# A change to a kernel

A Trainium2 kernel in raw Bass. Each change is traced through the code before it is run; then its result is given, and at the end why.

## The inputs

From the reference program:

~~~python
kernel_name = 'mk_conv_seq_d2_conv_nchw1024_07f928'
~~~

The reference program's inputs, by name, type and shape:

~~~text
x: float32 [2, 1024, 32, 32]
L0_conv_log_A: float32 [32]
L0_conv_w_dt: float32 [32]
L0_conv_b_dt: float32 []
L0_conv_g_ssm: float32 [32, 32]
L0_conv_b_ssm: float32 [32, 32]
L0_conv_g_ffn: float32 [32, 32]
L0_conv_b_ffn: float32 [32, 32]
L0_conv_W1: float32 [1024, 4096]
L0_conv_bb1: float32 [4096]
L0_conv_W2: float32 [4096, 1024]
L0_conv_bb2: float32 [1024]
L1_conv_Wt: float32 [512, 1024]
L1_conv_Wp: float32 [512, 1024]
L1_conv_Wg: float32 [512, 1024]
L1_conv_Wz: float32 [1024, 512]
L1_conv_gn_w: float32 [1024]
L1_conv_gn_b: float32 [1024]
~~~

## The kernel

This version passes the check below. Parts that the changes do not touch are left out, as marked.

~~~python
import math
import concourse.bass as bass
from concourse import mybir
F32 = mybir.dt.float32
F32R = mybir.dt.float32r
ACT = mybir.ActivationFunctionType
ALU = mybir.AluOpType
AX_X = mybir.AxisListType.X
P = 128
HALF = 512
B, S, ED, HID, CP = 2, 1024, 1024, 4096, 512
D = 32
ST, KT = S // P, ED // P
JB = 4
ROUNDS = HID // P // JB
OT = CP // P
RPT = P // D
LN_EPS = 1e-5
GAMMA = 1e-4
ALPHA2 = [(2.0 * GAMMA) ** k / math.factorial(k) * math.exp(-2.0 * GAMMA) for k in range(3)]
W1_SLABS = HID // P
SLABS = 2 * W1_SLABS + 4 * OT
TILES_FF = 2 * W1_SLABS
TILES_GP = TILES_FF + 4 * OT
TILES_T = TILES_GP + 2 * OT
TILES = TILES_T + 2 * ST
ROWS_Y = 1 + ST * ROUNDS
TR_AT = 1
BC_AT = 10
BACK_AT = BC_AT + KT // 2
BACKS = 2 * (2 * ST - BACK_AT)
CONST_DMAS = 1 + 2 * RPT
ACT_NORM = ST // 2
NORMS = 2 * ST - ACT_NORM
X_ACT = ST // 2
C_GS, C_BS, C_GF, C_BF, C_B1, C_GN, C_BN = 0, 8, 16, 24, 32, 64, 72
COLS = 80
def build(nc, x, slabs, w2, cols, bb2, w_dt, log_a, b_dt, consts, spread, out):
    K = 1024
    start = -(-nc.sbuf_base // 64) * 64
    def at(name, offset, shape, dt=F32):
        return nc.alloc_sbuf_tensor_at(name, shape, dt, offset=start + offset)
    acc = [at("acc0", 0, [P, ST, ED]), at("acc1", 32 * K, [P, ST, ED])]
    act_hi = [at("act_hi0", 32 * K, [P, KT, S], F32R), at("act_hi1", 0, [P, KT, S], F32R)]
    act_lo = at("act_lo", 64 * K, [P, KT, S], F32R)
    xe = at("xe", 32 * K, [P, ST, ED])
    hs = at("hs", 64 * K, [P, KT, S])
    hid_hi = at("hid_hi", 96 * K, [P, JB, S], F32R)
    hid_lo = at("hid_lo", 112 * K, [P, JB, S], F32R)
    xn = at("xn", 96 * K, [P, ST, ED])
    gsb = at("gsb", 96 * K, [P, OT, S])
    pg = at("pg", 112 * K, [P, 2, S])
    ppg = at("ppg", 120 * K, [P, S])
    w2_hi = at("w2_hi", 128 * K, [P, JB, ED], F32R)
    w2_lo = at("w2_lo", 144 * K, [P, JB, ED], F32R)
    zsb = at("zsb", 128 * K, [P, ST, ED])
    x_land = [xe, at("x_land1", 128 * K, [P, ST, ED])]
    w1_hi = at("w1_hi", 160 * K, [P, 2, ED], F32R)
    w1_lo = at("w1_lo", 168 * K, [P, 2, ED], F32R)
    raw = at("raw", 176 * K, [P, 2, ED])
    part = at("part", 184 * K, [P, 4, HALF])
    dec = at("dec", 184 * K, [P, 2, S // 4])
    decay_hi = at("decay_hi", 186 * K, [P, S], F32R)
    decay_lo = at("decay_lo", 192 * K, [P, S], F32R)
    bb2_b = at("bb2_b", 192 * K, [P, ED])
    spread_in = at("spread_in", 128 * K, [P, KT, P])
    spread_s = at("spread_s", 196 * K, [P, KT, P], F32R)
    o = 200 * K
    const_s = at("const_s", o, [P, P + KT * D]); o += 4 * (P + KT * D)
    ones = at("ones", o, [P, P]); o += 4 * P
    dtw = at("dtw", o, [P, KT, D]); o += 4 * KT * D
    col = at("col", o, [P, COLS]); o += 4 * COLS
    wcol = at("wcol", o, [P, 8]); o += 32
    drow = at("drow", o, [P, 8]); o += 32
    st6 = at("st6", o, [P, ST, 2, 6]); o += 48 * ST
    zst = at("zst", o, [P, 2 * ST, 6]); o += 24 * 2 * ST
    mv = at("mv", o, [P, ST, 2]); o += 8 * ST
    ve = at("ve", o, [P, ST]); o += 4 * ST
    rstd = at("rstd", o, [P, ST]); o += 4 * ST
    nmr = at("nmr", o, [P, ST]); o += 4 * ST
    mhalf = at("mhalf", o, [P, 8]); o += 32
    b1g = at("b1g", o, [P, 8]); o += 32
    gsum = at("gsum", o, [P, 2 * OT]); o += 8 * OT
    psum1 = at("psum1", o, [P, 2, OT]); o += 8 * OT
    s3 = at("s3", o, [P, 8]); o += 32
# ... lines 86 to 94 left out
    A = nc.alloc_psum_tensor("A", [P, 4, HALF], F32)
    C = nc.alloc_psum_tensor("C", [P, 4, HALF], F32)
    def pair(t, i):
        return t[:, 2 * (i % 2):2 * (i % 2) + 2, :]
    def flat(ap):
        return ap.rearrange("p a c -> p (a c)")
    sem = {}
    for n in ("const_in", "slab_in0", "slab_in1", "out_done", "ones_ready", "drow_ready", "negA_ready", "dtw_ready",
              "stats", "rows_ready", "ve_ready", "rstd_ready", "norm_ready", "tr_done", "xnT_ready", "dt_done", "xr_in", "spread_in", "tables_in", "bb2_in", "fn_lo", "nmr_ready", "norm_act", "x_norm_act", "xnT_dve", "decay_zero", "decay_hi_ready", "spread_ready", "fn_hi",
              "abs_ready", "relu_ready", "exp_ready", "log_ready", "sp_ready", "decay_ready", "bc_done", "scanned",
              "back_done", "radd_done", "bb2_added", "fn_tr_done", "fn_parts", "fn_split",
              "w_hi_ready", "w_ready", "tileA", "gelu_parts", "hid_split", "tileC", "yadded",
              "x1_hi", "x1_split", "g_ready", "pg_ready", "p_used", "s3_ready", "tot_done", "coef_ready",
              "t_lin", "t_used", "y_parts", "y_split", "z_ready", "z_stats", "zmv_ready", "mu_done", "mu_ready",
              "zw_ready", "var_done", "zve_ready", "zrstd_ready", "zscale_ready", "zbias_ready", "zn_ready",
              "add_dve", "add_pool", "dve_c", "alpha_ready", "b1_ready"):
        sem[n] = nc.alloc_semaphore(n)
    x_in = [nc.alloc_semaphore(f"x_in{i}") for i in range(ST)]
    slab_in = [sem["slab_in0"], sem["slab_in1"]]
    def slab_pos(g, j):
        return 8 * g + (0, 1, 4, 6)[j]
    W2_POS = (2, 3, 5, 7)
    def load_slab(sp, b, pos, slot, src):
        if not (isinstance(pos, int) and pos + SLABS * b < 2):
            sp.wait_ge(sem["w_ready"], pos + SLABS * b - 1)
        sp.dma_start(raw[:, slot, :], src).then_inc(slab_in[slot], 16)
    with nc.Block() as block:
        def adds(b):
            on_pool = [c for c in range(ST) if c % 2 or (b + 1 < B and c == ST - 2)]
            return on_pool, [c for c in range(ST) if c not in on_pool]
        def adds_before(b, who):
            return sum(len(adds(i)[who]) for i in range(b))
        def added(b, c):
            who = 0 if c in adds(b)[0] else 1
            return ("add_pool", "add_dve")[who], adds_before(b, who) + adds(b)[who].index(c) + 1
        def xnT(b, h):
            if b:
                return "xnT_ready", 2 * KT * b - KT // 2 + h + 1
            if h < KT:
                return "xnT_ready", h + 1
            return ("xnT_dve", (h - KT) // 2 + 1) if h % 2 else ("xnT_ready", KT + (h - KT) // 2 + 1)
        @block.sync
        def _(sp):
            def load_x(b, dst, sems, tiles=range(ST)):
                for st in tiles:
                    sp.dma_start(dst[:, st, :], x[b, st * P:(st + 1) * P, :]).then_inc(sems[st % len(sems)], 16)
# ... lines 141 to 147 left out
            def load_bb2(b):
                sp.wait_ge(sem["bc_done"], KT * (b + 1))
                sp.dma_start(bb2_b[:], bb2.partition_broadcast(P)).then_inc(sem["bb2_in"], 16)
            load_bb2(0)
            for b in range(B):
# ... lines 153 to 162 left out
                for m in range(W1_SLABS + 2, W1_SLABS + 4 * OT):
                    load_slab(sp, b, m + W1_SLABS, m % 2, slabs[m])
                    x0 = 2 * (m - W1_SLABS - 3)
                    if b + 1 < B and 0 <= x0 < ST:
                        if x0 == 0:
                            sp.wait_ge(sem["tileC"], ROWS_Y * (b + 1))
# ... lines 169 to 179 left out
            sp.wait_ge(sem["out_done"], 16 * ST * B)
        def fn_cut(i):
            return (slice(None), i % KT, slice(i // KT * HALF, (i // KT + 1) * HALF))
        def fn_bank(i):
            if i < KT:
                return C[:, i % 4, :]
            i = (i - KT) % 6
            return A[:, 2 * i + 1, :] if i < 2 else C[:, i - 2, :]
        @block.gpsimd
        def _(pool):
            pool.memset(ones[:], 1.0).then_inc(sem["ones_ready"], 1)
            pool.memset(mhalf[:], -0.5).then_inc(sem["ones_ready"], 1)
            def low(b, pos, slot, hi, lo):
                pool.wait_ge(sem["w_hi_ready"], SLABS * b + pos + 1)
                nc.gpsimd.tensor_tensor(lo, raw[:, slot, :], hi.bitcast(F32), ALU.subtract).then_inc(sem["w_ready"], 1)
            def low1(b, pos, ring):
                low(b, pos, pos_slot(pos), w1_hi[:, ring, :], w1_lo[:, ring, :])
            def pos_slot(pos):
                return pos % 2
            def inv_std(n, tiles, negative_mean=False, together=1):
                for st in tiles[::together]:
                    c = slice(st, st + together)
                    pool.wait_ge(sem["stats"], n + st + together)
                    nc.gpsimd.tensor_scalar(ve[:, c], mv[:, c, 1], LN_EPS, None, ALU.add).then_inc(sem["ve_ready"], together)
                    pool.wait_ge(sem["ve_ready"], n + st + together)
                    nc.gpsimd.tensor_tensor(rstd[:, c], ve[:, c], mhalf[:, 0:together], ALU.pow)\
                        .then_inc(sem["rstd_ready"], together)
                    if negative_mean and st < ACT_NORM:
                        pool.wait_ge(sem["rstd_ready"], n + st + together)
                        for t in range(st, st + together):
                            nc.gpsimd.tensor_scalar(nmr[:, t:t + 1], mv[:, t, 0:1], rstd[:, t:t + 1], -1.0, ALU.mult, ALU.mult)\
                                .then_inc(sem["nmr_ready"], 1)
            def z_inv_std(b):
                pool.wait_ge(sem["zve_ready"], b + 1)
                nc.gpsimd.tensor_tensor(zw[:, 3:4], zw[:, 2:3], mhalf[:, 0:1], ALU.pow).then_inc(sem["zrstd_ready"], 1)
            def z_adds(b, tiles):
                for c in tiles:
                    pool.wait_ge(sem["zn_ready"], ST * b + c + 1)
                    nc.gpsimd.tensor_tensor(zsb[:, c, :], zsb[:, c, :], acc[b][:, c, :], ALU.add)\
                        .then_inc(sem["add_pool"], 1)
            def clear_decay():
                for part_of in (decay_hi, decay_lo):
                    nc.gpsimd.memset(part_of[:].bitcast(F32), 0.0).then_inc(sem["decay_zero"], 1)
            clear_decay()
            pool.wait_ge(sem["ones_ready"], 2)
            inv_std(0, range(ST), negative_mean=True)
            low1(0, 0, 0)
            low1(0, 1, 1)
            for b in range(B):
                n0 = 2 * ST * b + ST
                if b == 0:
                    inv_std(n0, range(ST), negative_mean=True)
                else:
                    on_pool = adds(b - 1)[0]
                    z_inv_std(b - 1)
                    z_adds(b - 1, on_pool[:2])
                    inv_std(n0, range(ST // 2), negative_mean=True, together=4)
                    z_adds(b - 1, on_pool[2:3])
                    inv_std(n0, range(ST // 2, ST), together=4)
                    z_adds(b - 1, on_pool[3:])
                for i in range(1, 2 * KT, 2):
                    cut = fn_cut(i)
                    pool.wait_ge(sem["fn_hi"], 2 * KT * b + i + 1)
                    nc.gpsimd.tensor_tensor(act_lo[cut], part[:, i % 4, :], act_hi[b][cut].bitcast(F32), ALU.subtract)\
                        .then_inc(sem["fn_lo"], 1)
                with pool.Fori(0, ROUNDS) as g:
                    low(b, 8 * g + 2, 0, w2_hi[:, 0, :], w2_lo[:, 0, :])
                    low(b, 8 * g + 3, 1, w2_hi[:, 1, :], w2_lo[:, 1, :])
                    low(b, 8 * g + 4, 0, w1_hi[:, 0, :], w1_lo[:, 0, :])
                    low(b, 8 * g + 5, 1, w2_hi[:, 2, :], w2_lo[:, 2, :])
                    low(b, 8 * g + 6, 0, w1_hi[:, 1, :], w1_lo[:, 1, :])
                    low(b, 8 * g + 7, 1, w2_hi[:, 3, :], w2_lo[:, 3, :])
                    low(b, 8 * g + 8, 0, w1_hi[:, 0, :], w1_lo[:, 0, :])
                    low(b, 8 * g + 9, 1, w1_hi[:, 1, :], w1_lo[:, 1, :])
                for m in range(W1_SLABS + 2, W1_SLABS + 4 * OT):
                    if b + 1 < B and W1_SLABS + 3 * OT <= m < W1_SLABS + 3 * OT + 2:
                        h = (m - W1_SLABS - 3 * OT) * ST // 2
                        inv_std(2 * ST * (b + 1), range(h, h + ST // 2))
                    if b + 1 < B and m == W1_SLABS + 4 * OT - 2:
                        pool.wait_ge(sem["y_split"], 2 * OT * (b + 1))
                        clear_decay()
                    low1(b, m + W1_SLABS, m % 2)
                if b + 1 < B:
                    low1(b + 1, 0, 0)
                    low1(b + 1, 1, 1)
            z_inv_std(B - 1)
            z_adds(B - 1, adds(B - 1)[0])
        @block.scalar
        def _(act):
            def high(b, pos, loads, slot, dst, free):
                act.wait_ge(slab_in[slot], 16 * loads)
                if free:
                    act.wait_ge(sem[free[0]], free[1])
                nc.scalar.activation(dst, raw[:, slot, :], ACT.Copy).then_inc(sem["w_hi_ready"], 1)
            def high1(b, m):
                pos = m if m < 2 else m + W1_SLABS
                last = m - 2 if m >= 2 else m + W1_SLABS + 4 * OT - 2
                done = 2 * (last + 1) if last < W1_SLABS + 3 * OT else TILES_T + 4 * (last - W1_SLABS - 3 * OT + 1)
                done += TILES * (b if m >= 2 else b - 1)
                high(b, pos, SLABS // 2 * b + pos // 2 + 1, pos % 2, w1_hi[:, m % 2, :], ("tileA", done) if done > 0 else None)
            def transposed(b, h):
                k, n = h % KT, h // KT
                act.wait_ge(sem["tr_done"], 2 * KT * b + h + 1)
                nc.scalar.activation(hs[:, k, n * HALF:(n + 1) * HALF], C[:, h % 3, :], ACT.Identity,
                                     bias=col[:, C_BS + k:C_BS + k + 1], scale=col[:, C_GS + k:C_GS + k + 1])\
                    .then_inc(sem["xnT_ready"], 1)
            def z_norm(b):
                act.wait_ge(sem["zbias_ready"], b + 1)
                for c in range(ST):
                    nc.scalar.activation(zsb[:, c, :], zsb[:, c, :], ACT.Identity, bias=zbias[:, c:c + 1],
                                         scale=zscale[:, c:c + 1]).then_inc(sem["zn_ready"], 1)
            act.dma_start(drow[:, 2:3], b_dt.partition_broadcast(P)).then_inc(sem["const_in"], 16)
            for q in range(RPT):
# ... lines 293 to 308 left out
            def decays(b):
                act.wait_ge(sem["abs_ready"], b + 1)
                nc.scalar.activation(dec[:, 0, :], dec[:, 0, :], ACT.Exp).then_inc(sem["exp_ready"], 1)
                act.wait_ge(sem["exp_ready"], b + 1)
                nc.scalar.activation(dec[:, 0, :], dec[:, 0, :], ACT.Ln, bias=ones[:, 0:1]).then_inc(sem["log_ready"], 1)
                act.wait_ge(sem["sp_ready"], b + 1)
                nc.scalar.activation(dec[:, 0, :], dec[:, 1, :], ACT.Exp, scale=drow[:, 3:4])
                act.wait_ge(sem["decay_zero"], 2 * (b + 1))
                for j in range(4):
                    q = slice(j * D, (j + 1) * D)
                    nc.scalar.activation(decay_hi[q, j * S // 4:(j + 1) * S // 4], dec[q, 1, :], ACT.Exp, scale=drow[q, 3:4])\
                        .then_inc(sem["decay_hi_ready"], 1)
# ... lines 321 to 323 left out
            for b in range(B):
# ... lines 325 to 330 left out
                for i in range(2 * KT):
                    k = i % KT
                    act.wait_ge(sem["fn_tr_done"], 2 * KT * b + i + 1)
                    if i >= 4:
                        act.wait_ge(sem["fn_lo" if i % 2 else "fn_split"], KT * b + (i - 4) // 2 + 1)
                    nc.scalar.activation(part[:, i % 4, :], fn_bank(i), ACT.Identity, bias=col[:, C_BF + k:C_BF + k + 1],
                                         scale=col[:, C_GF + k:C_GF + k + 1]).then_inc(sem["fn_parts"], 1)
                if b:
                    act.wait_ge(sem["out_done"], 16 * ST * b)
                act.wait_ge(sem["fn_split"], KT * (b + 1))
                act.wait_ge(sem["fn_lo"], KT * (b + 1))
                def gelus(g, j):
                    for n in range(2):
                        i = 2 * j + n
                        u = TILES_FF * b + 8 * g + i
                        act.wait_ge(sem["tileA"], TILES * b + 8 * g + (3 if isinstance(g, int) and i == 1 else i + 1))
                        if not isinstance(u, int) or u >= 4:
                            act.wait_ge(sem["hid_split"], u - 3)
                        nc.scalar.activation(part[:, i % 4, :], A[:, i % 4, :], ACT.Gelu, bias=b1g[:, j:j + 1])
                        nc.scalar.activation(hid_hi[:, j, n * HALF:(n + 1) * HALF], A[:, i % 4, :], ACT.Gelu,
                                             bias=b1g[:, j:j + 1]).then_inc(sem["gelu_parts"], 1)
                def ff_round(g):
                    n0 = SLABS // 2 * b + 4 * g + 2
                    u0 = TILES * b + 8 * g
                    last = ("tileC", ROWS_Y * b + ST * g + 1)
                    high(b, 8 * g + 2, n0, 0, w2_hi[:, 0, :], last)
                    high(b, 8 * g + 3, n0, 1, w2_hi[:, 1, :], None)
                    act.wait_ge(sem["b1_ready"], ROUNDS * b + g + 1)
                    gelus(g, 0)
                    high(b, 8 * g + 4, n0 + 1, 0, w1_hi[:, 0, :], ("tileA", u0 + (3 if isinstance(g, int) else 2)))
                    high(b, 8 * g + 5, n0 + 1, 1, w2_hi[:, 2, :], None)
                    gelus(g, 1)
                    high(b, 8 * g + 6, n0 + 2, 0, w1_hi[:, 1, :], ("tileA", u0 + 4))
                    high(b, 8 * g + 7, n0 + 2, 1, w2_hi[:, 3, :], None)
                    gelus(g, 2)
                    gelus(g, 3)
                    high(b, 8 * g + 8, n0 + 3, 0, w1_hi[:, 0, :], ("tileA", u0 + 6))
                    high(b, 8 * g + 9, n0 + 3, 1, w1_hi[:, 1, :], ("tileA", u0 + 8))
                ff_round(0)
                with act.Fori(1, ROUNDS) as g:
# ... lines 371 to 382 left out
                for i in range(2 * OT):
                    act.wait_ge(sem["t_used"], 2 * OT * b + i + 1)
                    nc.scalar.activation(part[:, i % 4, :], part[:, i % 4, :], ACT.Identity, bias=coef[:, 0:1])\
                        .then_inc(sem["y_parts"], 1)
# ... lines 387 to 391 left out
                for i in range(2 * ST):
                    act.wait_ge(sem["tileA"], TILES * b + TILES_T + i + 1)
                    if b + 1 < B and i % 2 == 0:
                        act.wait_ge(sem["norm_ready"], NORMS * (b + 1) - X_ACT + i // 2 + 1)
                    nc.scalar.activation(zsb[:, i // 2, (i % 2) * HALF:(i % 2 + 1) * HALF], A[:, i % 4, :], ACT.Copy)\
                        .then_inc(sem["z_ready"], 1)
                    if b + 1 < B and TR_AT <= i < TR_AT + KT:
                        transposed(b + 1, 2 * (i - TR_AT))
                        transposed(b + 1, 2 * (i - TR_AT) + 1)
                    if b + 1 < B and i == TR_AT + KT - 1:
                        decays(b + 1)
                    if i % 4 == 3 and i < 8:
                        high1(b, W1_SLABS + 3 * OT + 2 + i // 4)
                    elif i == 11 and b + 1 < B:
                        high1(b + 1, 0)
                if b + 1 < B:
# ... lines 408 to 410 left out
        def _(dve):
            chain = [0]
            def link(ins):
                chain[0] += 1
                ins.then_inc(sem["dve_c"], 1)
                dve.wait_ge(sem["dve_c"], chain[0])
# ... lines 417 to 419 left out
            def normalise(n, st, src, dst):
                dve.wait_ge(sem["rstd_ready"], n + st + 1)
                nc.vector.tensor_scalar(dst[:, st, :], src[:, st, :], mv[:, st, 0:1], rstd[:, st:st + 1],
                                        ALU.subtract, ALU.mult).then_inc(sem["norm_ready"], 1)
            def split_part(i, name, v, dst):
                dve.wait_ge(sem[name], v)
                return nc.vector.tensor_tensor(dst[0], part[:, i % 4, :], dst[1].bitcast(F32), ALU.subtract)
            def minus_abs(b):
                dve.wait_ge(sem["dt_done"], b + 1)
                V = C[:, 3, 0:S // 4]
                nc.vector.tensor_scalar(dec[:, 0, :], V, drow[:, 2:3], 0.0, ALU.add, ALU.min)
                nc.vector.tensor_scalar(dec[:, 1, :], V, drow[:, 2:3], 0.0, ALU.add, ALU.max).then_inc(sem["relu_ready"], 1)
                dve.wait_ge(sem["relu_ready"], b + 1)
                nc.vector.tensor_tensor(dec[:, 0, :], dec[:, 0, :], dec[:, 1, :], ALU.subtract).then_inc(sem["abs_ready"], 1)
            def tile_stats(n, st, src):
                for h in range(2):
                    i = nc.vector.bn_stats(st6[:, st, h, :], src[:, st, h * HALF:(h + 1) * HALF])
                i.then_inc(sem["rows_ready"], 1)
            def tile_mv(n, st):
                dve.wait_ge(sem["rows_ready"], n + st + 1)
                nc.vector.bn_aggr(mv[:, st, :], st6[:, st, :, :].rearrange("p a c -> p (a c)")).then_inc(sem["stats"], 1)
            def x_stats(b, st):
                dve.wait_ge(x_in[st], 16 * (b + 1))
                tile_stats(2 * ST * b, st, x_land[b])
                if st:
                    tile_mv(2 * ST * b, st - 1)
            def z_add(b, c):
                dve.wait_ge(sem["zn_ready"], ST * b + c + 1)
                nc.vector.tensor_tensor(zsb[:, c, :], zsb[:, c, :], acc[b][:, c, :], ALU.add).then_inc(sem["add_dve"], 1)
            for st in range(ST):
# ... lines 450 to 452 left out
                if st == ST - 2:
                    dve.wait_ge(sem["tables_in"], 32)
                    dve.wait_ge(sem["const_in"], 16 * CONST_DMAS)
                    nc.vector.tensor_scalar(dtw[:], mask, wcol[:, 0:1], None, ALU.mult).then_inc(sem["dtw_ready"], 1)
            tile_mv(0, ST - 1)
            for st in range(ST - 2, ST):
# ... lines 459 to 466 left out
            def softplus(b):
                dve.wait_ge(sem["log_ready"], b + 1)
                nc.vector.tensor_tensor(dec[:, 1, :], dec[:, 1, :], dec[:, 0, :], ALU.add).then_inc(sem["sp_ready"], 1)
            def decay_split(b):
                dve.wait_ge(sem["decay_zero"], 2 * (b + 1))
                for j in range(4):
                    cut = (slice(j * D, (j + 1) * D), slice(j * S // 4, (j + 1) * S // 4))
                    dve.wait_ge(sem["decay_hi_ready"], 4 * b + j + 1)
                    nc.vector.tensor_tensor(decay_lo[cut], dec[cut[0], 0, :], decay_hi[cut].bitcast(F32), ALU.subtract)\
                        .then_inc(sem["decay_ready"], 1)
# ... lines 477 to 480 left out
            def scan(b, k):
                dve.wait_ge(sem["bc_done"], KT * b + k + 1)
                nc.vector.tensor_tensor_scan(hs[:, k, :], flat(pair(C if b else A, k)), hs[:, k, :], 0.0, ALU.mult, ALU.add)\
                    .then_inc(sem["scanned"], 1)
            def residual(b, k):
                if k == 0:
                    dve.wait_ge(sem["xr_in"], 16 * ST * (b + 1))
                dve.wait_ge(sem["back_done"], KT * b + k + 1)
                c = slice(k * P, (k + 1) * P)
                nc.vector.tensor_tensor(acc[b][:, :, c], flat(pair(C, k)).rearrange("p (s c) -> p s c", s=ST),
                                        acc[b][:, :, c], ALU.add).then_inc(sem["radd_done"], 1)
            for b in range(B):
                n0 = 2 * ST * b
                if b == 0:
                    for k in range(KT + 1):
                        if k < KT:
                            scan(0, k)
                        if k:
                            residual(0, k - 1)
                else:
                    for k in range(BACKS + 2, KT):
                        residual(b, k)
                dve.wait_ge(sem["radd_done"], KT * (b + 1))
                def ln_stats(st):
                    tile_stats(n0 + ST, st, acc[b])
                    if st:
                        tile_mv(n0 + ST, st - 1)
                def fn_part(i):
                    if i < 2 * KT:
                        if b and i < KT:
                            name, v = added(b - 1, i)
                            dve.wait_ge(sem[name], v)
                        dve.wait_ge(sem["fn_parts"], 2 * KT * b + i + 1)
                        nc.vector.tensor_copy(act_hi[b][fn_cut(i)], part[:, i % 4, :]).then_inc(sem["fn_hi"], 1)
                    if i % 2:
                        h = i - 1
                        split_part(h, "fn_hi", 2 * KT * b + h + 1, (act_lo[fn_cut(h)], act_hi[b][fn_cut(h)]))\
                            .then_inc(sem["fn_split"], 1)
                for st in range(ST):
                    ln_stats(st)
                tile_mv(n0 + ST, ST - 1)
                if b:
                    for c in adds(b - 1)[1]:
                        z_add(b - 1, c)
                for i in range(2 * KT):
                    fn_part(i)
                    if i < ST - ACT_NORM:
                        normalise(n0 + ST, ACT_NORM + i, acc[b], xn)
                dve.wait_ge(sem["norm_act"], ACT_NORM * (b + 1))
                def hid_parts(g):
                    for i in range(2 * JB):
                        cut = (slice(None), i // 2, slice((i % 2) * HALF, (i % 2 + 1) * HALF))
                        split_part(i, "gelu_parts", TILES_FF * b + 8 * g + i + 1, (hid_lo[cut], hid_hi[cut]))\
                            .then_inc(sem["hid_split"], 1)
                def round_bias(g):
                    nc.vector.tensor_scalar(b1g[:, 0:JB], col[:, bass.ds(C_B1 + JB * g, JB)], 0.0, None, ALU.add)\
                        .then_inc(sem["b1_ready"], 1)
                round_bias(0)
                def add_y(g, st):
                    dve.wait_ge(sem["tileC"], ROWS_Y * b + ST * g + st + 2)
                    nc.vector.tensor_tensor(acc[b][:, st, :], flat(pair(C, st)), acc[b][:, st, :], ALU.add)\
                        .then_inc(sem["yadded"], 1)
                def x1_part(st):
                    dve.wait_ge(sem["x1_hi"], ST * b + st + 1)
                    nc.vector.tensor_tensor(act_lo[:, st, :], acc[b][:, st, :], act_hi[b][:, st, :].bitcast(F32), ALU.subtract)\
                        .then_inc(sem["x1_split"], 1)
# ... lines 547 to 581 left out
                for i in range(2 * OT + 1):
                    if i < 2 * OT:
# ... lines 584 to 589 left out
                        nc.vector.tensor_tensor(part[:, i % 4, :], A[:, i % 4, :], part[:, i % 4, :], ALU.mult)\
                            .then_inc(sem["t_used"], 1)
                    if i:
                        h = i - 1
                        cut = (slice(None), h // 2, slice((h % 2) * HALF, (h % 2 + 1) * HALF))
                        split_part(h, "y_parts", 2 * (2 * OT * b + i), (hid_lo[cut], hid_hi[cut])).then_inc(sem["y_split"], 1)
                    if b + 1 < B and i < ST:
                        x_stats(b + 1, i)
                if b + 1 < B:
                    n1 = 2 * ST * (b + 1)
                    tile_mv(n1, ST - 1)
                    dve.wait_ge(sem["tileA"], TILES * b + TILES_T)
                    for st in range(ST // 2):
                        normalise(n1, st, x_land[b + 1], xe)
                for i in range(2 * ST):
                    dve.wait_ge(sem["z_ready"], 2 * ST * b + i + 1)
                    nc.vector.bn_stats(zst[:, i, :], zsb[:, i // 2, (i % 2) * HALF:(i % 2 + 1) * HALF])\
                        .then_inc(sem["z_stats"], 1)
                    if b + 1 < B:
                        if i == 0:
                            for st in range(ST // 2, ST):
                                normalise(n1, st, x_land[b + 1], xe)
                        elif i == TR_AT + KT - 1:
                            minus_abs(b + 1)
                            softplus(b + 1)
                            decay_split(b + 1)
                        elif i >= BACK_AT:
                            residual(b + 1, 2 * (i - BACK_AT))
                            residual(b + 1, 2 * (i - BACK_AT) + 1)
                        elif i >= BC_AT:
                            scan(b + 1, 2 * (i - BC_AT))
                            scan(b + 1, 2 * (i - BC_AT) + 1)
                dve.wait_ge(sem["z_stats"], 2 * ST * (b + 1))
                nc.vector.bn_aggr(zmv[:, 0:2], zst[:].rearrange("p a c -> p (a c)")).then_inc(sem["zmv_ready"], 1)
                dve.wait_ge(sem["zmv_ready"], b + 1)
                if b + 1 < B:
                    residual(b + 1, BACKS)
                dve.wait_ge(sem["mu_done"], b + 1)
                link(nc.vector.tensor_scalar(zmv[:, 2:3], A[:, 3, 0:1], 1.0 / P, None, ALU.mult))
                link(nc.vector.tensor_tensor(zmv[:, 3:4], zmv[:, 0:1], zmv[:, 2:3], ALU.subtract))
                link(nc.vector.tensor_tensor(zmv[:, 4:5], zmv[:, 3:4], zmv[:, 3:4], ALU.mult))
                nc.vector.tensor_tensor(zw[:, 0:1], zmv[:, 4:5], zmv[:, 1:2], ALU.add).then_inc(sem["zw_ready"], 1)
                if b + 1 < B:
                    residual(b + 1, BACKS + 1)
                dve.wait_ge(sem["var_done"], b + 1)
                nc.vector.tensor_scalar(zw[:, 2:3], A[:, 3, 8:9], 1.0 / P, LN_EPS, ALU.mult, ALU.add)\
                    .then_inc(sem["zve_ready"], 1)
                dve.wait_ge(sem["zrstd_ready"], b + 1)
                nc.vector.tensor_scalar(zscale[:], col[:, C_GN:C_GN + ST], zw[:, 3:4], None, ALU.mult)\
                    .then_inc(sem["zscale_ready"], 1)
                dve.wait_ge(sem["zscale_ready"], b + 1)
                link(nc.vector.tensor_scalar(zbias[:], zscale[:], zmv[:, 2:3], -1.0, ALU.mult, ALU.mult))
                nc.vector.tensor_tensor(zbias[:], zbias[:], col[:, C_BN:C_BN + ST], ALU.add).then_inc(sem["zbias_ready"], 1)
            for c in adds(B - 1)[1]:
                z_add(B - 1, c)
        @block.tensor
        def _(pe):
            def three(dst, hi, lo, rhs_hi, rhs_lo, first, last):
                nc.tensor.matmul(dst, hi, rhs_hi, start=first, stop=False)
                nc.tensor.matmul(dst, hi, rhs_lo, start=False, stop=False)
                return nc.tensor.matmul(dst, lo, rhs_hi, start=False, stop=last)
            def slab_tile(bank, ring, n, off=0, kn=KT, width=P, before=None):
                for k in range(kn):
                    if before:
                        before(k)
                    c = slice(k * width + off, k * width + off + P)
                    r = slice(n * HALF, (n + 1) * HALF)
                    last = three(A[:, bank, :], w1_hi[:, ring, c], w1_lo[:, ring, c], act_hi[b][:, k, r], act_lo[:, k, r],
                                 k == 0, k == kn - 1)
                return last.then_inc(sem["tileA"], 1)
            pe.wait_ge(sem["tables_in"], 32)
            pe.wait_ge(sem["ones_ready"], 2)
            def transpose_x(b, h):
                k, n = h % KT, h // KT
                if k == 0 and b == 0 and n == 0:
                    pe.wait_ge(sem["x_norm_act"], X_ACT)
                elif k == 0:
                    pe.wait_ge(sem["norm_ready"], NORMS * b - X_ACT + ST // 2 * (n + 1))
                if h >= 3:
                    name, v = xnT(b, h - 3)
                    pe.wait_ge(sem[name], v)
                for q in range(ST // 2):
                    i = nc.tensor.transpose(C[:, h % 3, q * P:(q + 1) * P],
                                            xe[:, n * ST // 2 + q, k * P:(k + 1) * P], ident)
                i.then_inc(sem["tr_done"], 1)
            def rows_dt(b, h):
                k, n = h % KT, h // KT
                name, v = xnT(b, h)
                pe.wait_ge(sem[name], v)
                for j in (2 * n, 2 * n + 1):
                    i = nc.tensor.matmul(C[j * D:(j + 1) * D, 3, 0:S // 4], dtw[:, k, :],
                                         hs[:, k, j * S // 4:(j + 1) * S // 4], start=k == 0, stop=k == KT - 1)
                if h == 2 * KT - 1:
                    i.then_inc(sem["dt_done"], 1)
            for h in range(2 * KT):
                transpose_x(0, h)
                if h == 2:
                    pe.wait_ge(sem["dtw_ready"], 1)
                if h >= 2:
                    rows_dt(0, h - 2)
            rows_dt(0, 2 * KT - 2)
            rows_dt(0, 2 * KT - 1)
            pe.wait_ge(sem["spread_ready"], 1)
            def spread_decay(b, k):
                if k >= 2:
                    pe.wait_ge(sem["scanned"], KT * b + k - 1)
                for n in range(2):
                    for low, decay in enumerate((decay_hi, decay_lo)):
                        i = nc.tensor.matmul(pair(C if b else A, k)[:, n, :], spread_s[:, k, :],
                                             decay[:, n * HALF:(n + 1) * HALF], start=not low, stop=low == 1)
                i.then_inc(sem["bc_done"], 1)
            def scan_back(b, k):
                pe.wait_ge(sem["scanned"], KT * b + k + 1)
                if k >= 2:
                    pe.wait_ge(sem["radd_done"], KT * b + k - 1)
                dst = flat(pair(C, k))
                for st in range(ST):
                    i = nc.tensor.transpose(dst[:, st * P:(st + 1) * P], hs[:, k, st * P:(st + 1) * P], ident)
                i.then_inc(sem["back_done"], 1)
            pe.wait_ge(sem["decay_ready"], 4)
            for k in range(KT + 1):
                if k < KT:
                    spread_decay(0, k)
                if k:
                    scan_back(0, k - 1)
            for b in range(B):
                if b:
                    for k in range(BACKS + 2, KT):
                        scan_back(b, k)
                def transpose_fn(i):
                    n, k = i // KT, i % KT
                    if k == 0 and n == 0:
                        pe.wait_ge(sem["norm_act"], ACT_NORM * (b + 1))
                    elif k == 0:
                        pe.wait_ge(sem["norm_ready"], NORMS * (b + 1) - X_ACT)
                    if 4 <= i < KT:
                        pe.wait_ge(sem["fn_parts"], 2 * KT * b + i - 3)
                    elif i >= KT + 2:
                        pe.wait_ge(sem["fn_parts"], 2 * KT * b + i - 5)
                    for q in range(ST // 2):
                        ins = nc.tensor.transpose(fn_bank(i)[:, q * P:(q + 1) * P],
                                                  xn[:, n * ST // 2 + q, k * P:(k + 1) * P], ident)
                        if i == 0 and q == 0:
                            ins.then_inc(sem["tileC"], 1)
                    ins.then_inc(sem["fn_tr_done"], 1)
                pe.wait_ge(sem["radd_done"], KT * (b + 1))
                for i in range(KT):
                    transpose_fn(i)
                def ff_round(g):
                    for i in (0, 2, 1, 3, 4, 5, 6, 7) if isinstance(g, int) else range(2 * JB):
                        j, n = i // 2, i % 2
                        if n == 0:
                            pe.wait_ge(sem["w_ready"], SLABS * b + slab_pos(g, j) + 1)
                        if not isinstance(g, int) or i >= 4:
                            pe.wait_ge(sem["gelu_parts"], TILES_FF * b + 8 * g + i - 3)
                        if isinstance(g, int) and i == 1:
                            pe.wait_ge(sem["fn_split"], KT * (b + 1))
                            pe.wait_ge(sem["fn_lo"], KT * (b + 1))
                        slab_tile(i % 4, j % 2, n, before=feature_tile if isinstance(g, int) and i == 0 else None)
                    for st in range(ST):
                        v = ST * ROUNDS * b + ST * g + st
                        if not isinstance(v, int) or v >= 2:
                            pe.wait_ge(sem["yadded"], v - 1)
                        for j in range(JB):
                            if st == 0:
                                pe.wait_ge(sem["w_ready"], SLABS * b + 8 * g + W2_POS[j] + 1)
                                pe.wait_ge(sem["hid_split"], TILES_FF * b + 8 * g + 2 * j + 2)
                            s = slice(st * P, (st + 1) * P)
                            for n in range(2):
                                r = slice(n * HALF, (n + 1) * HALF)
                                ins = three(pair(C, st)[:, n, :], hid_hi[:, j, s], hid_lo[:, j, s], w2_hi[:, j, r],
                                            w2_lo[:, j, r], j == 0, j == JB - 1)
                        ins.then_inc(sem["tileC"], 1)
                def feature_tile(k):
                    transpose_fn(KT + k)
                    pe.wait_ge(sem["fn_lo" if k % 2 else "fn_split"], KT * b + k // 2 + 1)
                ff_round(0)
                with pe.Fori(1, ROUNDS) as g:
                    ff_round(g)
                def gp_tiles(o):
                    for w in range(2):
                        pe.wait_ge(sem["w_ready"], SLABS * b + 2 * W1_SLABS + 2 * o + w + 1)
                        if isinstance(o, int):
                            pe.wait_ge(sem["gelu_parts"], TILES_FF * (b + 1))
                        elif w == 0:
                            pe.wait_ge(sem["g_ready"], 2 * OT * b + 2 * o)
                        else:
                            pe.wait_ge(sem["p_used"], OT * b + o)
                        for n in range(2):
                            for k in range(KT):
                                if isinstance(o, int) and w == 0 and n == 0:
                                    pe.wait_ge(sem["x1_split"], ST * b + k + 1)
                                c = slice(k * P, (k + 1) * P)
                                r = slice(n * HALF, (n + 1) * HALF)
                                ins = three(A[:, 2 * w + n, :], w1_hi[:, w, c], w1_lo[:, w, c], act_hi[b][:, k, r],
                                            act_lo[:, k, r], k == 0, k == KT - 1)
                            ins.then_inc(sem["tileA"], 1)
                gp_tiles(0)
                with pe.Fori(1, OT) as o:
                    gp_tiles(o)
                def t_tile(o, i):
                    if i % 2 == 0:
                        pe.wait_ge(sem["w_ready"], SLABS * b + 2 * W1_SLABS + 2 * OT + o + 1)
                    slab_tile(i % 4, (i // 2) % 2, i % 2)
                pe.wait_ge(sem["g_ready"], 2 * OT * (b + 1))
                for i in range(2):
                    t_tile(0, i)
                pe.wait_ge(sem["s3_ready"], b + 1)
                nc.tensor.matmul(C[:, 0, 0:3], ones[:], s3[:, 0:3], start=True, stop=True).then_inc(sem["tot_done"], 1)
                pe.wait_ge(sem["p_used"], OT * (b + 1))
                for i in range(2, 2 * OT):
                    if i >= 4:
                        pe.wait_ge(sem["t_used"], 2 * OT * b + i - 3)
                    t_tile(i // 2, i)
                pe.wait_ge(sem["t_used"], 2 * OT * (b + 1))
                for i in range(2 * ST):
                    q, sub, n = i // 4, (i // 2) % 2, i % 2
                    if i % 4 == 0:
                        pe.wait_ge(sem["w_ready"], SLABS * b + 2 * W1_SLABS + 3 * OT + q + 1)
                    if i >= 4:
                        pe.wait_ge(sem["z_ready"], 2 * ST * b + i - 3)
                    for k in range(OT):
                        if i < 2:
                            pe.wait_ge(sem["y_split"], 2 * OT * b + 2 * k + n + 1)
                        c = slice(k * 2 * P + sub * P, k * 2 * P + (sub + 1) * P)
                        r = slice(n * HALF, (n + 1) * HALF)
                        ins = three(A[:, i % 4, :], w1_hi[:, q % 2, c], w1_lo[:, q % 2, c], hid_hi[:, k, r],
                                    hid_lo[:, k, r], k == 0, k == OT - 1)
                    ins.then_inc(sem["tileA"], 1)
                    if b + 1 < B and TR_AT <= i < TR_AT + KT:
                        for h in (2 * (i - TR_AT), 2 * (i - TR_AT) + 1):
                            transpose_x(b + 1, h)
                            if h >= 2:
                                rows_dt(b + 1, h - 2)
                    if b + 1 < B and i == TR_AT + KT - 1:
                        rows_dt(b + 1, 2 * KT - 2)
                        rows_dt(b + 1, 2 * KT - 1)
                    if b + 1 < B and i >= BACK_AT:
                        if i == BACK_AT:
                            pe.wait_ge(sem["scanned"], KT * (b + 2))
                        scan_back(b + 1, 2 * (i - BACK_AT))
                        scan_back(b + 1, 2 * (i - BACK_AT) + 1)
                    elif b + 1 < B and i >= BC_AT:
                        if i == BC_AT:
                            pe.wait_ge(sem["decay_ready"], 4 * (b + 2))
                        spread_decay(b + 1, 2 * (i - BC_AT))
                        spread_decay(b + 1, 2 * (i - BC_AT) + 1)
                if b + 1 < B:
                    scan_back(b + 1, BACKS)
                    scan_back(b + 1, BACKS + 1)
                pe.wait_ge(sem["zmv_ready"], b + 1)
                nc.tensor.matmul(A[:, 3, 0:2], ones[:], zmv[:, 0:2], start=True, stop=True).then_inc(sem["mu_done"], 1)
                pe.wait_ge(sem["zw_ready"], b + 1)
                nc.tensor.matmul(A[:, 3, 8:9], ones[:], zw[:, 0:1], start=True, stop=True).then_inc(sem["var_done"], 1)
def kernel(**inputs):
    import numpy as np
    import concourse.bacc as bacc
    from concourse.bass_utils import run_bass_kernel_spmd
    v = {k: np.asarray(a) for k, a in inputs.items()}
    def slab(wt, width):
        r, c = wt.shape
        return wt.reshape(r // P, P, c // width, width).transpose(2, 1, 0, 3).reshape(c // width, P, r // P * width)
    wt, wp, wg, wz = (v["L1_conv_" + n].T for n in ("Wt", "Wp", "Wg", "Wz"))
    gp = np.stack([slab(wg, P), slab(wp, P)], axis=1).reshape(2 * OT, P, ED)
    by_tile = lambda a: a.reshape(-1, P).T
    eye = np.eye(P, dtype=np.float32)
    row_of = (np.arange(ED) // D)
    onehot = (row_of[:, None] == np.arange(D)[None, :]).astype(np.float32)
    arrays = {
        "x": v["x"].reshape(B, S, ED),
        "slabs": np.concatenate([slab(v["L0_conv_W1"], P), gp, slab(wt, P), slab(wz, 2 * P)], axis=0),
        "w2": v["L0_conv_W2"].reshape(W1_SLABS, P, ED),
        "cols": np.concatenate([by_tile(v[n].reshape(-1)) for n in (
            "L0_conv_g_ssm", "L0_conv_b_ssm", "L0_conv_g_ffn", "L0_conv_b_ffn", "L0_conv_bb1",
            "L1_conv_gn_w", "L1_conv_gn_b")], axis=1),
        "bb2": v["L0_conv_bb2"].reshape(ED),
# ... lines 866 to 873 left out
    args = [nc.dram_tensor(k, a.shape, mybir.dt.from_np(a.dtype), kind="ExternalInput").ap() for k, a in arrays.items()]
    out = nc.dram_tensor("out", (B, S, ED), F32, kind="ExternalOutput").ap()
# ... lines 876 to 879 left out
~~~

## The check

Each version is built for the chip and then run in the instruction-level simulator with its race detector on. The run must end, and the outputs must be finite and agree with the reference within bounds. A version can fail by a data race, a semaphore race, a deadlock, NaN or inf, wrong values, a read of memory that it has not written, or a refusal by the build. The simulator fills memory that was never written with NaN and refuses most reads of bytes that still belong to an earlier tile.

## Change 1, to the kernel above

~~~diff
--- before.py
+++ after.py
@@ -26,7 +26,7 @@
 TILES = TILES_T + 2 * ST
 ROWS_Y = 1 + ST * ROUNDS
 TR_AT = 1
-BC_AT = 10
+BC_AT = 11
 BACK_AT = BC_AT + KT // 2
 BACKS = 2 * (2 * ST - BACK_AT)
 CONST_DMAS = 1 + 2 * RPT
@@ -233,7 +233,7 @@
                     on_pool = adds(b - 1)[0]
                     z_inv_std(b - 1)
                     z_adds(b - 1, on_pool[:2])
-                    inv_std(n0, range(ST // 2), negative_mean=True, together=4)
+                    inv_std(n0, range(ST // 2), negative_mean=True, together=2)
                     z_adds(b - 1, on_pool[2:3])
                     inv_std(n0, range(ST // 2, ST), together=4)
                     z_adds(b - 1, on_pool[3:])
@@ -651,7 +651,7 @@
             def slab_tile(bank, ring, n, off=0, kn=KT, width=P, before=None):
                 for k in range(kn):
                     if before:
-                        before(k)
+                        before(n, k)
                     c = slice(k * width + off, k * width + off + P)
                     r = slice(n * HALF, (n + 1) * HALF)
                     last = three(A[:, bank, :], w1_hi[:, ring, c], w1_lo[:, ring, c], act_hi[b][:, k, r], act_lo[:, k, r],
@@ -742,10 +742,12 @@
                             pe.wait_ge(sem["w_ready"], SLABS * b + slab_pos(g, j) + 1)
                         if not isinstance(g, int) or i >= 4:
                             pe.wait_ge(sem["gelu_parts"], TILES_FF * b + 8 * g + i - 3)
+                        if isinstance(g, int) and i == 2:
+                            transpose_fn(2 * KT - 2)
+                            transpose_fn(2 * KT - 1)
                         if isinstance(g, int) and i == 1:
-                            pe.wait_ge(sem["fn_split"], KT * (b + 1))
-                            pe.wait_ge(sem["fn_lo"], KT * (b + 1))
-                        slab_tile(i % 4, j % 2, n, before=feature_tile if isinstance(g, int) and i == 0 else None)
+                            pe.wait_ge(sem["fn_parts"], 2 * KT * (b + 1) - 1)
+                        slab_tile(i % 4, j % 2, n, before=feature_tile if isinstance(g, int) and i < 2 else None)
                     for st in range(ST):
                         v = ST * ROUNDS * b + ST * g + st
                         if not isinstance(v, int) or v >= 2:
@@ -760,9 +762,10 @@
                                 ins = three(pair(C, st)[:, n, :], hid_hi[:, j, s], hid_lo[:, j, s], w2_hi[:, j, r],
                                             w2_lo[:, j, r], j == 0, j == JB - 1)
                         ins.then_inc(sem["tileC"], 1)
-                def feature_tile(k):
-                    transpose_fn(KT + k)
-                    pe.wait_ge(sem["fn_lo" if k % 2 else "fn_split"], KT * b + k // 2 + 1)
+                def feature_tile(n, k):
+                    pe.wait_ge(sem["fn_lo" if k % 2 else "fn_split"], KT * b + KT // 2 * n + k // 2 + 1)
+                    if n == 0 and k >= 2:
+                        transpose_fn(KT + k - 2)
                 ff_round(0)
                 with pe.Fori(1, ROUNDS) as g:
                     ff_round(g)
@@ -801,12 +804,13 @@
                     if i >= 4:
                         pe.wait_ge(sem["t_used"], 2 * OT * b + i - 3)
                     t_tile(i // 2, i)
-                pe.wait_ge(sem["t_used"], 2 * OT * (b + 1))
                 for i in range(2 * ST):
                     q, sub, n = i // 4, (i // 2) % 2, i % 2
                     if i % 4 == 0:
                         pe.wait_ge(sem["w_ready"], SLABS * b + 2 * W1_SLABS + 3 * OT + q + 1)
-                    if i >= 4:
+                    if i < 4:
+                        pe.wait_ge(sem["t_used"], 2 * OT * (b + 1) - 3 + i)
+                    else:
                         pe.wait_ge(sem["z_ready"], 2 * ST * b + i - 3)
                     for k in range(OT):
                         if i < 2:
~~~

### Trace

1. The diff, in order.
- `BC_AT` goes 10→11, so `BACK_AT` goes 14→15 and `BACKS` 4→2. This touches PE and DVE work during the z tiles, PSUM C, and `bc_done`, `scanned`, `back_done`, `radd_done`.
- Pool: the first half of the second LN for b=1 runs with `together=2`. This touches `ve`, `rstd`, `nmr`.
- `before(k)` becomes `before(n, k)`.
- `ff_round(0)`: transposes 14 and 15 move in front of tile 2, tile 1 waits on `fn_parts`, and `feature_tile` now serves tiles 0 and 1.
- `feature_tile` waits first, then issues `KT + k - 2`.
- z tiles: the single `t_used` wait is split over i=0..3.

2. `BC_AT`: are all eight k still covered, once each? For b=0, z loop i=11..14 runs `spread_decay(1, 2*(i-11))` and its successor, giving k=0..7. At i=15, `scan_back` 0 and 1 run; after the loop 2 and 3; at b=1 `range(BACKS + 2, KT)` gives 4..7. DVE mirrors this: scans at 11..14, residuals 0 and 1 at 15, then `residual(b + 1, BACKS)`=2, then 3, then 4..7. The sets match.

3. Can that order hang? PE at i=14 needs z_ready 11, then spread k=6 needs scanned 8+5 and k=7 needs 8+6. DVE ran scans 0..5 at its i=11..13, needing z_ready up to 14, and PE tile 13 is already issued. PE at i=15 needs z_ready 12, issues tile 15, then waits scanned 16. DVE scans 6 and 7 need z_ready 15, which comes from tile 14. DVE at i=15 needs z_ready 16, and tile 15 was issued before PE's wait. After the loop, `scan_back(1,2)` waits radd_done 9 (residual 0), and 3 waits 10. DVE's `zmv_ready` follows residuals 0 and 1, and residual 2 needs only back_done 11. `scan_back(1,4)` waits radd_done 11, and 5 waits 12 (residual 3, after `zw_ready`); PE's mu and var matmuls precede both. No cycle.

4. Who else could depend on the later broadcast? `load_bb2` waits `bc_done` in lines partly left out. ACT's `high1(b + 1, 0)` at i=11 needs a slab from SP. If SP held that slab behind bc_done 16, the old code would also have stuck: its k=6 needed DVE's scans at i=12, hence z_ready 13, behind that same `high1`. So that slab is not behind it. `hs` (64K, shared with `act_lo`) is now read by `scan_back` 4..7 at b=1. `act_lo` is written only after fn transposes, which follow `pe.wait_ge(sem["radd_done"], KT * (b + 1))`. That read is ordered.

5. Pool `together=2`, b=1, n0=24. Trips st=0 and 2 wait stats 26 and 28. `ve_ready` increments by 2 and is awaited at 26 and 28; `rstd_ready` the same; then the `together=4` call takes it to 32. `nmr` gets t=0,1 then 2,3, still four increments. `mhalf[:, 0:2]` lies inside the 8 columns memset to -0.5. Earlier readers of `nmr` and `rstd` columns 0..3 are closed for DVE by `dve.wait_ge(sem["norm_act"], ...)` in b=0, before these stats. Totals unchanged.

6. `feature_tile(0,k)`. Bank map: i=8→A1, 9→A3, 10..13→C0..C3, 14→A1, 15→A3. Does the operand wait match? Even k waits fn_split KT*b+k//2+1; the DVE's h=k split is number k/2+1. Odd k waits fn_lo k//2+1; Pool's i=k is number (k-1)/2+1. For n=1, index 8+k adds 4 = KT//2. `act_hi` for the same k precedes both through `fn_hi`. Operands are covered.

7. Could waiting before transposing starve the pipeline? At k=0 PE needs fn_split 1, at k=7 fn_lo 4. These come from parts 0..7, whose transposes ran before `ff_round(0)`. ACT parts 4..7 need fn_split/fn_lo 1 and 2, which DVE and Pool supply from parts 0..3. Transpose 8 (at k=2) needs norm_ready 12*(b+1)-4, and DVE issues those norms by its fn_part 3, which needs only fn_parts 4. For b=1, `added(0, i)` comes from Pool z_adds and DVE `z_add`, both ahead of the fn loops. No starvation.

8. Bank reuse: transpose 10 (C0) waits fn_parts 5, covering part 4; 13 waits 8, covering part 7; 14 (A1) waits 9, covering part 8; 15 (A3) waits 10, covering part 9. Tile 0's open group is in A0, and every transpose interleaved with it is in another bank, so no start flag clears A0. Transposes 14 and 15 sit between groups.

9. Do tiles 1 and 3 overwrite banks still being read? Tile 1 (A1) waits fn_parts 15, so part 14 is out. Tile 3 (A3) needs part 15 out. Nothing explicit stands there, but tile 1's `feature_tile(1,7)` waits fn_lo KT*b+8, Pool's i=15, which needs fn_hi 16, which needs fn_parts 16. A3 is free, and n=1 operands for tile 3 are complete.

10. Transposes 14 and 15 now come after the `w_ready` wait for pos 1 at i=2. Could ACT supply that weight too late? Its `high1(b,1)` call is in unseen lines. Pool's `low1(b,1,1)` precedes Pool's fn loop, and ACT part 5 needs fn_lo 1, so in a code that ends, that `high1` must precede part 5. The weight does not hang on transposes 14 or 15.

11. The removed waits (fn_split 8, fn_lo 8 at tile 1) also guarded C before the y matmuls. `feature_tile(1,6)` and `(1,7)` reach the same counts before tile 1 ends. ACT's gelus still follow its own fn_split and fn_lo waits, so `xn` (96K) is not overwritten by `hid_hi` early. Gelu order (tileA 1, then 3 for i=1) matches the 0,2,1 tile order.

12. `t_used` split: for b=0, i=0..3 waits 5,6,7,8, meaning t tiles 4..7 in A0..A3 were consumed, each the bank being written. `hid_hi` is read under y_split 2k+n+1. The first x transposes into C need norm_ready, issued by DVE after its whole t loop, so the old barrier's cover of the totals in C0 stays. DVE lines 584 to 589 are left out; the printed `t_used` multiply is the last printed read of A for that tile.

13. Callers of `slab_tile` with `before`: only this one, and its signature matches.

14. Weighing: no fault was found. The riskiest new access is tile 3 writing A3 without its own wait; it is closed by `pe.wait_ge(sem["fn_lo" if k % 2 else "fn_split"], KT * b + KT // 2 * n + k // 2 + 1)` at n=1, k=7. The remaining doubt lies in the left-out SP and ACT lines. The forecast is a pass.

Verdict before the run: it passes the check (chance of passing: 91 in 100).

### Result

The version passed the check.

## Why change 1 passed

A near version failed with a data race:

~~~text
PsumBankConflict: PSUM bank conflict (core 0): PE WRITE(A) and the earlier Activation READ(A) both use PSUM bank 1, partitions 0-31, and nothing orders them: the earlier instruction is Activation instruction #55 and engine PE is only synchronized with Activation instructions through #50.
Prior Instruction I-845 : ACT Activation wait:S[fn_split]>=6 out=[dt.float32@part_69_set+1024:[[2048, 128], [1, 512]]] in=[dt.float32@A_set+512:[[2048, 128], [1, 512]], dt.float32@col_79_set+30:[[80, 128], [1, 1]], dt.float32@col_79_set+22:[[80, 128], [1, 1]], 0] func=ActivationFunctionType.Identity  update:S[fn_parts]++1
[cut]
~~~

From that version to this one:

~~~diff
--- before.py
+++ after.py
@@ -746,4 +746,6 @@
                             transpose_fn(2 * KT - 2)
                             transpose_fn(2 * KT - 1)
+                        if isinstance(g, int) and i == 1:
+                            pe.wait_ge(sem["fn_parts"], 2 * KT * (b + 1) - 1)
                         slab_tile(i % 4, j % 2, n, before=feature_tile if isinstance(g, int) and i < 2 else None)
                     for st in range(ST):
~~~

The easiest place to break is PSUM bank A1 in `ff_round(0)`. `transpose_fn(2 * KT - 2)`, feature transpose 14, lands in A1, because `fn_bank(14)` gives (14-8)%6=0. ACT copies it out as part 14. Tile 1 then writes A1, in the order 0, 2, 1.

The line that keeps this right is `pe.wait_ge(sem["fn_parts"], 2 * KT * (b + 1) - 1)`. It asks for 15 parts when b=0, and part 14 is the fifteenth.

The near version lacks only that wait. Its message names the reader by its operands: `fn_split>=6` is (14-4)//2+1, `part_69_set+1024` is slot 14%4=2, and columns 30 and 22 are `C_BF`+6 and `C_GF`+6. So the reader is part 14, ACT #55. The PE writer is likely tile 1's first matmul. There `feature_tile(1, 0)` waits only for `fn_split` 5, and DVE reaches that after `fn_parts` 10, which is part 9. Five ACT instructions before #55 is #50, exactly the sync the message states.

The deciding rule is the Trainium skill's PSUM page: two engines must not touch one bank and quadrant at the same time. The message reports the same conflict. Bank A3 needs no wait of its own: `feature_tile(1, 7)` waits for `fn_lo` 8, which implies `fn_parts` 16 before tile 3. A chip run is not run.

The trace in hindsight. The forecast was right. Step 9 decided it: it named the `fn_parts` 15 wait for A1 and the `fn_lo` 8 chain for A3, and both recount.

Step 5 is false in "Earlier readers of nmr and rstd columns 0..3 are closed for DVE by" the `norm_act` wait. The latest printed readers of `rstd` columns 0..3 are `normalise(n1, st, x_land[b + 1], xe)`, issued after that wait. They are ordered instead through `norm_ready`, the x transposes, the scan, `back_done` and `radd_done` 16, ahead of the new stats.

Steps 4, 10 and 12 leaned partly on left-out lines. The pass settles, for the simulator, their doubts about the slab order and the totals in C0.

To carry over. When transposes that borrow a PSUM bank move later among matmul tiles, check that the next tile written to that bank waits for the last evacuation of it, counting the part index against what the remaining operand waits already imply.
